# A change to a kernel

A Trainium2 kernel in Tile. Each change is traced through the code before it is run; then its result is given, and at the end why.

## The inputs

The reference program's inputs, by name, type and shape:

~~~text
L0_attn_u: float32 [2, 1024, 128]
L0_attn_W_in: float32 [772, 128]
L0_attn_conv_w: float32 [512, 4]
L0_attn_conv_b: float32 [512]
L0_attn_dt_bias: float32 [4]
L0_attn_A_log: float32 [4]
L0_attn_D: float32 [4]
L0_attn_norm_weight: float32 [256]
L0_attn_W_out: float32 [128, 256]
L0_ffn_w1: float32 [8, 128, 64]
L0_ffn_b1: float32 [8, 64]
L0_ffn_w2: float32 [8, 64, 128]
L0_ffn_b2: float32 [8, 128]
L0_ffn_centroids: float32 [8, 128]
L0_ffn_w_route: float32 [8, 128]
L1_attn_Wq: float32 [128, 128]
L1_attn_Wk: float32 [128, 128]
L1_attn_Wv: float32 [128, 128]
L1_attn_Wb: float32 [128]
L1_attn_ln_g: float32 [128]
L1_attn_ln_b: float32 [128]
L1_ffn_router_w: float32 [8, 128]
L1_ffn_experts_bias: float32 [8]
L1_ffn_w1: float32 [8, 128, 256]
L1_ffn_w3: float32 [8, 128, 256]
L1_ffn_w2: float32 [8, 256, 128]
L1_ffn_sw1: float32 [1, 128, 256]
L1_ffn_sw3: float32 [1, 128, 256]
L1_ffn_sw2: float32 [1, 256, 128]
L2_attn_ln_g: float32 [128]
L2_attn_ln_b: float32 [128]
L2_attn_w_qkv: float32 [128, 384]
L2_attn_b_qkv: float32 [384]
L2_attn_w_gate: float32 [128, 128]
L2_attn_b_gate: float32 [128]
L2_attn_w_proj: float32 [128, 128]
L2_attn_b_proj: float32 [128]
L2_ffn_norm1_w: float32 [128]
L2_ffn_Wq: float32 [128, 128]
L2_ffn_Wk: float32 [128, 32]
L2_ffn_Wv: float32 [128, 32]
L2_ffn_Wo: float32 [128, 128]
L2_ffn_norm2_w: float32 [128]
L2_ffn_router_w: float32 [128, 8]
L2_ffn_router_b: float32 [8]
L2_ffn_W1: float32 [8, 128, 512]
L2_ffn_b1: float32 [8, 512]
L2_ffn_W2: float32 [8, 128, 512]
L2_ffn_b2: float32 [8, 512]
L2_ffn_W3: float32 [8, 512, 128]
L2_ffn_b3: float32 [8, 128]
L3_attn_norm_w: float32 [128]
L3_attn_op_w: float32 [128, 128]
L3_attn_op_b: float32 [128]
L3_attn_f_in_w: float32 [514, 64]
L3_attn_f_conv_w: float32 [384, 4]
L3_attn_f_conv_b: float32 [384]
L3_attn_f_dt_bias: float32 [2]
L3_attn_f_A_log: float32 [2]
L3_attn_f_D: float32 [2]
L3_attn_f_gnorm_w: float32 [128]
L3_attn_f_outp_w: float32 [64, 128]
L3_attn_b_in_w: float32 [514, 64]
L3_attn_b_conv_w: float32 [384, 4]
L3_attn_b_conv_b: float32 [384]
L3_attn_b_dt_bias: float32 [2]
L3_attn_b_A_log: float32 [2]
L3_attn_b_D: float32 [2]
L3_attn_b_gnorm_w: float32 [128]
L3_attn_b_outp_w: float32 [64, 128]
L3_ffn_router_w: float32 [16, 128]
L3_ffn_router_bias: float32 [16]
L3_ffn_up_proj: float32 [16, 128, 64]
L3_ffn_gate_proj: float32 [16, 128, 64]
L3_ffn_down_proj: float32 [16, 64, 128]
L3_ffn_sh_gate: float32 [128, 128]
L3_ffn_sh_up: float32 [128, 128]
L3_ffn_sh_down: float32 [128, 128]
~~~

## The kernel

This version passes the check below. Parts that the changes do not touch are left out, as marked.

~~~python
from contextlib import ExitStack
import numpy as np
import concourse.bacc as bacc
import concourse.bass as bass
import concourse.tile as tile
from concourse import mybir
from concourse.bass_utils import run_bass_kernel_spmd
F32 = mybir.dt.float32
F32R = mybir.dt.float32r
I32 = mybir.dt.int32
AF = mybir.ActivationFunctionType
ALU = mybir.AluOpType
AX = mybir.AxisListType
PSUM = bass.MemoryType.PSUM
DRAM = bass.MemoryType.DRAM
P = 128
NB, SEQ = 2, 1024
T = NB * SEQ
NT = T // P
TPB = SEQ // P
G = 4
NG = NT // G
LATE = [b * NG // NB + n for n in range(NG // NB) for b in range(NB)]
# ... lines 24 to 77 left out
def pack_l0(i):
# ... lines 79 to 91 left out
    k.add("wr", np.asarray(i["L0_ffn_w_route"]).T)
    return k
def pack_e0(i):
# ... lines 95 to 98 left out
    copy = np.arange(32) // 8
    k.add("b2", np.tile(np.asarray(i["L0_ffn_b2"]), (4, 1)))
    k.add("glow", -(copy % 2).astype(np.float32)[:, None])
    k.add("blow", -(copy // 2).astype(np.float32)[:, None])
    spread = np.repeat(np.eye(8, dtype=np.float32), 64, axis=1)
    k.add("spread", np.tile(spread, (4, 1)) * (copy < 2)[:, None])
    return k
def pack_l1(i):
# ... lines 107 to 111 left out
    while b < P:
# ... lines 113 to 120 left out
    k.add("wr", np.asarray(i["L1_ffn_router_w"]).T)
    k.add("br", rows_to_all(i["L1_ffn_experts_bias"]))
# ... lines 123 to 126 left out
def pack_l2(i):
# ... lines 128 to 136 left out
    half = P // 2
    theta = f(1.0) / f(10000.0) ** (np.arange(half, dtype=f) / f(half))
    ang = np.arange(SEQ, dtype=f)[:, None] * theta[None, :].astype(f)
    ang = ang.astype(f).reshape(TPB, P, half).transpose(1, 0, 2)
# ... lines 141 to 159 left out
    k.add("wr", i["L2_ffn_router_w"])
    k.add("br", rows_to_all(i["L2_ffn_router_b"]))
# ... lines 162 to 173 left out
def pack_l3(i):
# ... lines 175 to 190 left out
    k.add("wr", np.asarray(i["L3_ffn_router_w"]).T)
    k.add("br", rows_to_all(i["L3_ffn_router_bias"]))
# ... lines 193 to 213 left out
class Kern:
    def __init__(self, tc, c):
        self.tc, self.nc, self.c = tc, tc.nc, c
        self.turn = 0
        self.table, self.users = None, []
    def phase(self, name):
        table = self.nc.scalar.preload_act_table_set(name)
        for op in self.users or [self.table] * (self.table is not None):
            self.behind(table, op)
        self.table, self.users = table, []
    def act(self, out, in_, func, **kw):
        op = self.nc.scalar.activation(out, in_, func, **kw)
        if self.table is not None:
# ... lines 227 to 239 left out
    def copy(self, out, in_):
        self.turn += 1
        if self.turn % 2:
            self.nc.scalar.copy(out, in_)
        else:
            self.nc.vector.tensor_copy(out, in_)
    def mm(self, out, lhsT, rhs, start=True, stop=True):
        self.nc.tensor.matmul(out, lhsT=lhsT, rhs=rhs, start=start, stop=stop)
    def to_feature_major(self, ps, src, dst, g):
# ... lines 249 to 251 left out
        self.copy(dst[:, g * G * P : (g + 1) * G * P], pt.rearrange("p a b -> p (a b)"))
# ... lines 253 to 277 left out
    def normalise(self, pool, ps, x, xn, xT, xs=None, ms=None):
        for g in range(NG):
            mv, rs = self.moments(pool, lambda j: x[:, g * G + j, :], G, 1e-5, "ln")
            if ms is not None:
# ... lines 282 to 285 left out
            if xs is not None:
# ... lines 287 to 307 left out
    def top2(self, pool, lg, E):
# ... lines 309 to 311 left out
        cur, found = lg, []
        both = pool.tile([P, 2, NT, E], F32, name="rhot", tag="rhot")
        for n in range(2):
            t = lambda s, w: pool.tile(w, F32, name=f"r{s}{n}", tag=f"r{s}{n}")
            m, hot, at = t("m", [P, NT]), both[:, n], t("at", [P, NT])
            nc.vector.tensor_reduce(m, cur, AX.X, ALU.max)
            nc.vector.tensor_tensor(hot, cur, m.unsqueeze(2).to_broadcast(big), ALU.is_equal)
            nc.vector.tensor_mul(hot, hot, rev)
            nc.vector.tensor_reduce(at, hot, AX.X, ALU.max)
# ... lines 321 to 327 left out
    def behind(self, op, first):
        self.tc.add_manual_dep(op.ins, first.ins.name, mybir.DependencyInfo(mybir.DependencyClass.NoSync, mybir.DependencyReason.SCHED_ONLY), reason="order")
# ... lines 330 to 341 left out
    def group_logits(self, ps, tag, lg, xT, g, w, bias, E):
        pl = ps.tile([P, G, E], F32, name="plg", tag=tag)
        for j in range(G):
            i = g * G + j
            self.mm(pl[:, j, :], xT[:, i * P : (i + 1) * P], w)
        self.nc.vector.tensor_add(grp(lg, g), pl, bias.unsqueeze(1).to_broadcast([P, G, E]))
    def logits(self, pool, ps, xT, w, bias, E):
# ... lines 349 to 351 left out
        lg = pool.tile([P, NT, E], F32, name="lg", tag="lg")
        self.nc.vector.tensor_add(lg, pl, bias.unsqueeze(1).to_broadcast([P, NT, E]))
        return lg
    def add_scaled(self, acc, i, out, w):
        self.nc.vector.scalar_tensor_tensor(acc[:, i, :], out, w, acc[:, i, :], ALU.mult, ALU.add)
class StateSpace:
    def __init__(self, K, pool, ps, parts):
        self.K, self.pool, self.ps, self.parts = K, pool, ps, parts
        for k, m in enumerate(parts):
            m["state"], m["halo"], m["front"], m["decay"], m["key"] = {}, {}, {}, {}, k
    def steps(self, dt):
        K, pool, ps, parts = self.K, self.pool, self.ps, self.parts
# ... lines 364 to 377 left out
        for k, m in enumerate(parts):
            na = m.get("rate")
            if na is None:
# ... lines 381 to 388 left out
    def stacked(self, units):
        K, ps = self.K, self.ps
# ... lines 391 to 393 left out
        for m, b, n in units:
# ... lines 395 to 397 left out
            l0 = (self.start(m, b, n) - b * TPB) * P
            near, far = (0, 2) if m["back"] else (2, 0)
            X = m["X"]
            made.append((m, xs, sz, [X[:, b, l0 + near : l0 + near + W], X[:, b, l0 + far : l0 + far + W]]))
# ... lines 402 to 418 left out
    def front(self, units, busy=False):
        nc, K, ps = self.K.nc, self.K, self.ps
# ... lines 421 to 435 left out
        for k in range(nx + 2):
# ... lines 437 to 440 left out
            for (m, xr, xs, sz, cols), px in zip(made, banks):
                base = 0 if m["back"] else 3
                nc.scalar.activation(xs[:, k, :], px, AF.Identity, bias=m["cb"][:, k : k + 1], scale=m["cw"][:, k, 3:4])
                K.copy(xr[:, k, base : base + W], px)
# ... lines 445 to 448 left out
        for (m, b, n), (_, xr, _, _, _) in zip(units, made):
            if n < TPB // G - 1:
# ... lines 451 to 461 left out
    def start(m, b, n):
        return b * TPB + (TPB // G - 1 - n if m["back"] else n) * G
    def decay(self, m, b, n, home, bufs, busy=False):
        K, ps = self.K, self.ps
# ... lines 466 to 472 left out
        bank = lambda name, shape=[P, W]: ps.tile(shape, F32, name=name, tag="ps")
# ... lines 474 to 493 left out
    def unit(self, m, b, n, busy=False):
        K, ps = self.K, self.ps
# ... lines 496 to 504 left out
        bank = lambda name, shape=[P, W]: ps.tile(shape, F32, name=name, tag="ps")
# ... lines 506 to 509 left out
        heads = lambda a: a.rearrange("p g (h q) -> p g h q", q=64)
        each = lambda a, k: a[:, i0 : i0 + G, 2 * k : 2 * k + 2].unsqueeze(3).to_broadcast([P, G, 2, 64])
        for k in range(nx + 1):
# ... lines 513 to 515 left out
            if k < nx:
                nc.vector.tensor_mul(heads(xdt[:, k]), heads(pt), each(m["dt"], k))
                pool.tensor_mul(heads(xst[:, k]), heads(xdt[:, k]), each(m["rest"], k))
            else:
                nc.scalar.copy(Bt, pt)
# ... lines 521 to 532 left out
        order = range(G - 1, -1, -1) if back else range(G)
        for a, j in enumerate(order):
            states.append((j, state))
            if n == TPB // G - 1 and a == G - 1:
# ... lines 537 to 540 left out
            for k in range(nx):
                if state is None:
                    nc.vector.tensor_copy(new[:, k, :], pst[:, k, :])
                    continue
                for h in range(2):
                    half = slice(64 * h, 64 * h + 64)
                    nc.vector.scalar_tensor_tensor(new[:, k, half], state[:, k, half], m["dec"][:, i0 + j, 2 * k + h : 2 * k + h + 1], pst[:, k, half], ALU.mult, ALU.add)
# ... lines 548 to 552 left out
        for k in range(nx):
            py = bank("py")
            for j in range(G):
                for h in range(2):
                    half = slice(64 * h, 64 * h + 64)
                    K.mm(py[half, j * P : (j + 1) * P], xdt[:, k, j, half], E[:, j, 2 * k + h, :])
            nc.vector.scalar_tensor_tensor(y[:, k, :], xs[:, k, :], m["D"][:, k : k + 1], py, ALU.mult, ALU.add)
            live = [(j, st) for j, st in states if st is not None]
# ... lines 561 to 582 left out
def together(*parts):
    live = list(parts)
    while live:
        live = [p for p in live if next(p, p) is not p]
def grp(a, g):
    return a[:, g * G : (g + 1) * G, :]
def layer0(K, x, xn, xT, w, e):
    nc, tc, c = K.nc, K.tc, K.c
    with ExitStack() as es:
        pa = es.enter_context(tc.tile_pool(name="a0", bufs=1))
        pf = es.enter_context(tc.tile_pool(name="f0", bufs=1))
        sa = es.enter_context(tc.tile_pool(name="sa0", bufs=5, space=PSUM))
        sf = es.enter_context(tc.tile_pool(name="sf0", bufs=3, space=PSUM))
        K.phase("sqrt_and_others")
        ms = pf.tile([P, NT], F32, name="ms")
        K.normalise(pf, sf, x, xn, xT, None, ms)
# ... lines 599 to 604 left out
        pcn = sf.tile([P, 8], F32, name="pcn", tag="ps")
        K.mm(pcn, cn, c["ident"][:8, :8])
        wr = pf.tile([P, 20], F32, name="wr")
        nc.vector.tensor_copy(wr[:, :8], pcn)
        nc.vector.tensor_copy(wr[:, 8:16], w["wr"])
        nc.vector.tensor_copy(wr[:, 16:], w["wdt"])
        pl = sf.tile([P, NT, 20], F32, name="pl", tag="ps")
        for i in range(NT):
            K.mm(pl[:, i, :], xT[:, i * P : (i + 1) * P], wr)
# ... lines 614 to 625 left out
        for n in range(TPB // G):
            space.front([(m, b, n) for b in range(NB)])
        K.phase("exp_and_others")
        space.steps(pl[:, :, 16:])
        together(*(space.decay(m, b, 0, pa, 2) for b in range(NB)))
# ... lines 631 to 634 left out
        lg = pf.tile(big, F32, name="lg")
        nc.vector.tensor_mul(lg, pl[:, :, :8], rn.unsqueeze(2).to_broadcast(big))
        nc.vector.tensor_add(lg, lg, pl[:, :, 8:16])
        m1, m2, _ = K.top2(pf, lg, 8)
        keep = pf.tile(big, F32, name="keep")
        gates = pf.tile(big, F32, name="gates")
        nc.vector.tensor_tensor(keep, lg, m2.unsqueeze(2).to_broadcast(big), ALU.is_ge)
        nc.vector.tensor_sub(gates, lg, m1.unsqueeze(2).to_broadcast(big))
# ... lines 643 to 646 left out
        nc.vector.tensor_reduce(gs, gates, AX.X, ALU.add)
# ... lines 648 to 656 left out
        nc.scalar.copy(high, e["b2"])
        nc.vector.scalar_tensor_tensor(b2, high.bitcast(F32), e["blow"], e["b2"], ALU.mult, ALU.add)
        acc = {}
        def experts(g):
            pt = sf.tile([32, G, P], F32, name="pgt", tag="ps")
# ... lines 662 to 664 left out
            nc.scalar.copy(high, pt)
            nc.vector.scalar_tensor_tensor(gT, high.bitcast(F32), e["glow"], pt, ALU.mult, ALU.add)
            hT = []
            for k in range(4):
                ph = sf.tile([P, 512], F32, name="ph", tag="ps")
                K.mm(ph, e["w1"][:, k * P : (k + 1) * P], xT[:, g * 512 : (g + 1) * 512])
                hT.append(pf.tile([P, 512], F32, name="hT", bufs=6))
                K.act(hT[k], ph, AF.Gelu, bias=e["b1"][:, k : k + 1])
                pg = sf.tile([P, 512], F32, name="pg", tag="ps")
                K.mm(pg, spread[:, k * P : (k + 1) * P], gT.rearrange("p a b -> p (a b)"))
                nc.vector.tensor_mul(hT[k], hT[k], pg)
            po = sf.tile([P, G, P], F32, name="po", tag="ps")
            for j in range(G):
                for k in range(4):
                    K.mm(po[:, j, :], hT[k][:, j * P : (j + 1) * P], e["w2"][:, k, :], k == 0, False)
                K.mm(po[:, j, :], gT[:, j, :], b2, False, True)
            acc[g] = grp(xn, g)
            K.copy(acc[g], po)
        for n in range(TPB // G):
            if n:
                K.phase("exp_and_others")
                together(*(space.decay(m, b, n, pa, 2) for b in range(NB)))
                K.phase("gelu_and_others")
            together(*(space.unit(m, b, n) for b in range(NB)))
            for g in LATE[n * NB : n * NB + NB]:
# ... lines 690 to 695 left out
        K.table, K.users = None, []
def layer1(K, x, xn, xT, w, inp):
    nc, tc, c = K.nc, K.tc, K.c
    four = [P, G, P]
    with ExitStack() as es:
        pa = es.enter_context(tc.tile_pool(name="a1", bufs=1))
        pg = es.enter_context(tc.tile_pool(name="g1", bufs=1))
        pf = es.enter_context(tc.tile_pool(name="f1", bufs=1))
        sa = es.enter_context(tc.tile_pool(name="sa1", bufs=4, space=PSUM))
        sf = es.enter_context(tc.tile_pool(name="sf1", bufs=4, space=PSUM))
        K.normalise(pf, sf, x, xn, xT, inp["lists"][0])
        with tc.tile_pool(name="r1", bufs=1) as pr:
            m1, m2, hot = K.top2(pr, K.logits(pr, sf, xT, w["wr"], w["br"], 8), 8)
            d = Dispatch(K, pf, pr, sf, hot, 8, P, inp["lists"])
# ... lines 710 to 716 left out
        def block(n0):
# ... lines 718 to 729 left out
            pt = sf.tile([P, 2, P], F32, name="pxb", tag="ps")[:, :m, :]
# ... lines 731 to 733 left out
            K.copy(xbT, pt)
            pgt = sf.tile([P, 2, 2, P], F32, name="pgb", tag="ps")[:, :m]
            put = sf.tile([P, 2, 2, P], F32, name="pub", tag="ps")[:, :m]
# ... lines 737 to 744 left out
            po = sf.tile([P, 2, P], F32, name="pob", tag="ps")[:, :m, :]
# ... lines 746 to 749 left out
            K.copy(yb, po)
# ... lines 751 to 758 left out
        def shared(g):
            rhs = xT[:, g * 512 : (g + 1) * 512]
            hT = pe.tile([P, 2, 512], F32, name="hT")
            for k in range(2):
                pgt = sf.tile([P, 512], F32, name="pgt", tag="ps")
                put = sf.tile([P, 512], F32, name="put", tag="ps")
# ... lines 765 to 768 left out
                nc.vector.tensor_mul(hT[:, k, :], sg, put)
            po = sf.tile(four, F32, name="po", tag="ps")
            for j in range(G):
                for k in range(2):
                    K.mm(po[:, j, :], hT[:, k, j * P : (j + 1) * P], t2[:, k, :], k == 0, k == 1)
            K.copy(grp(acc, g), po)
# ... lines 775 to 777 left out
        def delta(g, side):
# ... lines 779 to 805 left out
            for src, dst in ((kg, kT), (kb, kbT)):
# ... lines 807 to 809 left out
                K.copy(dst, pt)
# ... lines 811 to 815 left out
            K.copy(LT, pl)
# ... lines 817 to 823 left out
            for lv in range(7):
# ... lines 825 to 827 left out
                if lv == 0:
# ... lines 829 to 833 left out
                    K.copy(Tm, pt)
# ... lines 835 to 841 left out
                K.copy(U, pu)
# ... lines 843 to 860 left out
            K.copy(grp(WT, g), pt)
# ... lines 862 to 865 left out
            K.copy(grp(TV, g), pt)
        S = [None] * NB
        def scan(t):
            for b in range(NB):
                i = b * TPB + t
# ... lines 871 to 880 left out
                nc.scalar.copy(o[:, i, :], po)
                if t < TPB - 1:
# ... lines 883 to 895 left out
            nc.gpsimd.tensor_mul(grp(o, g), grp(o, g), w["g"].unsqueeze(1).to_broadcast(four))
            nc.gpsimd.tensor_add(grp(o, g), grp(o, g), w["b"].unsqueeze(1).to_broadcast(four))
        together(*(delta(g, b) for b, g in enumerate(LATE[:NB])))
        for n0 in range(0, d.n, 2):
            block(n0)
        for t in range(G):
            scan(t)
        together(*(delta(g, b) for b, g in enumerate(LATE[NB:])))
        for g in LATE[:NB]:
            close(g)
        for t in range(G, TPB):
            scan(t)
        for g in LATE[NB:]:
            close(g)
        for g in range(NG):
            shared(g)
        K.table, K.users = None, []
        for g in LATE:
            d.fetch(pe, acc, g, w12)
            K.act(grp(acc, g), grp(acc, g), AF.Silu)
            nc.vector.tensor_mul(grp(acc, g), grp(acc, g), grp(o, g))
            nc.vector.tensor_add(grp(x, g), grp(x, g), grp(acc, g))
def layer2(K, x, xn, xT, w, inp):
    nc, tc, c = K.nc, K.tc, K.c
    four = [P, G, P]
    flat = lambda a: a.rearrange("p a b -> p (a b)")
    with ExitStack() as es:
        keep = es.enter_context(tc.tile_pool(name="k2", bufs=1))
        s = keep.tile([P, NT, P], F32, name="s")
        h = keep.tile([P, NT, P], F32, name="h")
        hT = keep.tile([P, T], F32, name="hnT")
        rs = keep.tile([P, NT], F32, name="rs")
        lg = keep.tile([P, NT, 8], F32, name="lg")
        r2 = keep.tile([P, NT], F32, name="r2")
        normed = {}
        def norm(gs):
            for i in range(gs[0] * G, gs[-1] * G + G):
                K.sumsq(keep, rs[:, i : i + 1], h[:, i, :])
            at = slice(gs[0] * G, gs[-1] * G + G)
            K.powers(rs[:, at], rs[:, at], 1.0 / P, 1e-6)
            for g in gs:
                normed[g] = keep.tile(four, F32, name="hn", bufs=2)
                for j in range(G):
                    i = g * G + j
                    nc.vector.scalar_tensor_tensor(normed[g][:, j, :], h[:, i, :], rs[:, i : i + 1], w["n2"], ALU.mult, ALU.mult)
                nc.sync.dma_start(inp["lists"][0].rearrange("(i p) d -> p i d", p=P)[:, g * G : (g + 1) * G, :], normed[g])
        def hidden_columns(g, ps, tag):
            pt = ps.tile(four, F32, name="tp", tag=tag)
            for j in range(G):
                nc.tensor.transpose(pt[:, j, :], normed[g][:, j, :], c["ident"])
            K.copy(hT[:, g * G * P : (g + 1) * G * P], flat(pt))
        with ExitStack() as e1:
            pf = e1.enter_context(tc.tile_pool(name="f2", bufs=1))
            K.phase("sqrt_and_others")
            seqs = [Attention(K, pf, xn, w, h, b) for b in range(NB)]
            ms = keep.tile([P, NT], F32, name="ms")
            with tc.tile_pool(name="sn2", bufs=8, space=PSUM) as sn, tc.tile_pool(name="p2", bufs=1) as pp:
                n1 = w["n1"].rearrange("p (f two) -> p f two", two=2)
                turn = {}
                for n, a in (("cos", 0), ("sin", 0), ("cos", 1), ("sin", 1)):
                    turn[n, a] = pp.tile([P, TPB, 64], F32, name=f"{n}{a}")
                    nc.gpsimd.tensor_mul(turn[n, a], w[n], n1[:, :, a].unsqueeze(1).to_broadcast([P, TPB, 64]))
                K.normalise(pp, sn, x, xn, xT, None, ms)
                K.rsqrt(r2, ms, 1.0, 1e-5)
                for a in seqs:
                    a.prepare(pp, sn, ms, turn)
            for rate, log in inp["rates"]:
                nc.scalar.activation(rate, log, AF.Exp)
            pl = e1.enter_context(tc.tile_pool(name="l2", bufs=1))
            for a in seqs:
                a.loop = pl
            K.phase("natural_log_exp_and_others")
            with tc.manual_schedule(engines={mybir.EngineType.PE}):
                with ExitStack() as e3:
                    sm = e3.enter_context(tc.tile_pool(name="sm2", bufs=3, space=PSUM))
# ... lines 971 to 979 stand in the diff
        with ExitStack() as e2:
            pa = e2.enter_context(tc.tile_pool(name="a2", bufs=1))
# ... lines 982 to 991 stand in the diff
                w12 = K.pair_softmax(pf, K.lead(pf, m1, m2, d.last))
            pe = e2.enter_context(tc.tile_pool(name="e2", bufs=1))
            linear = linear_attention(K, pa, sa, xT, r2, w, s)
            turns = [0, 0, d.n // 2, d.n - 1]
            loaded = {}
            def load_rows(n):
                loaded[n] = pf.tile([P, 2, P], F32, name="xb", bufs=3)
                for r in range(2):
                    d.load(loaded[n][:, r, :], 2 * n + r)
            for n in range(d.n):
                for m in range(0 if n == 0 else n + 2, min(n + 3, d.n)):
                    load_rows(m)
                for _ in range(turns.count(n)):
                    next(linear)
                t = pf.tile([P, inp["rows"].shape[2]], F32, name="tw", bufs=3)
                d.weights(t, n, inp["rows"])
                xb = loaded.pop(n)
                pt = sf.tile([P, 2, P], F32, name="pxb", tag="ps")
                for r in range(2):
                    nc.tensor.transpose(pt[:, r, :], xb[:, r, :], c["ident"])
                xbT = pf.tile([P, 2 * P], F32, name="xbT", bufs=2)
                K.copy(xbT, flat(pt))
                hh = pe.tile([P, 4, 2 * P], F32, name="hh", bufs=2)
                for k0 in (0, 2):
                    p1 = sf.tile([P, 2, 2 * P], F32, name="p1", tag="ps")
                    p2 = sf.tile([P, 2, 2 * P], F32, name="p2", tag="ps")
                    for k in (k0, k0 + 1):
                        K.mm(p1[:, k - k0, :], t[:, k * P : (k + 1) * P], xbT)
                        K.mm(p2[:, k - k0, :], t[:, 512 + k * P : 512 + (k + 1) * P], xbT)
                        sg = pf.tile([P, 2 * P], F32, name="sg", bufs=3)
                        nc.scalar.activation(sg, p1[:, k - k0, :], AF.Silu, bias=t[:, 1536 + k : 1537 + k])
                        nc.vector.scalar_tensor_tensor(hh[:, k, :], p2[:, k - k0, :], t[:, 1540 + k : 1541 + k], sg, ALU.add, ALU.mult)
                po = sf.tile([P, 2, P], F32, name="po", tag="ps")
                for r in range(2):
                    for k in range(4):
                        K.mm(po[:, r, :], hh[:, k, r * P : (r + 1) * P], t[:, 1024 + k * P : 1024 + (k + 1) * P], k == 0, k == 3)
                yb = pf.tile([P, 2, P], F32, name="yb", bufs=3)
                nc.vector.tensor_add(yb, po, t[:, 1544:].unsqueeze(1).to_broadcast([P, 2, P]))
                for r in range(2):
                    d.store(yb[:, r, :], 2 * n + r)
            K.table, K.users = None, []
            for g in range(NG):
                d.fetch(pe, h, g, w12)
                K.act(grp(h, g), grp(h, g), AF.Silu)
                nc.vector.tensor_mul(grp(h, g), grp(h, g), grp(s, g))
                nc.vector.tensor_add(grp(x, g), grp(x, g), grp(h, g))
class Dispatch:
    def __init__(self, K, keep, pool, ps, chosen, E, R, lists, room=None):
        self.K, self.n, self.R, self.E = K, blocks_of(R, E), R, E
        self.xs, self.ys = lists
        self.out = []
        nc, tc, c = K.nc, K.tc, K.c
        big = [P, E, NT]
        flat = lambda a: a.rearrange("p a b -> p (a b)")
        turned = lambda a: a.rearrange("p e t -> p t e")
        tile = lambda n, shape, dt=F32: pool.tile(shape, dt, name="d" + n, tag="d" + n)
        less, ones, both = tile("lt", [P, P], F32R), tile("on", [P, P], F32R), tile("bo", big, F32R)
        nc.vector.tensor_scalar_mul(less, c["ge"], -1.0)
        nc.vector.tensor_copy(ones, c["ones"])
        nc.vector.tensor_add(turned(both), chosen[:, 0], chosen[:, 1])
        pr = ps.tile([P, 2, E, NT], F32, name="pr", tag="ps")
        K.mm(flat(pr[:, 0]), ones, flat(both))
        K.mm(flat(pr[:, 1]), less, flat(both))
        fresh = tile("fr", big)
        nc.gpsimd.memset(fresh, 1.0)
        nc.gpsimd.memset(fresh[:, :, 0], 0.0)
        cur = tile("cu", big)
        nc.vector.tensor_tensor_scan(flat(cur), flat(fresh), flat(pr[:, 0]), 0.0, ALU.mult, ALU.add)
        shape = [P, E, T // R]
        more = tile("mo", shape)
        marks = c["marks"].rearrange("p (a b) -> p a b", b=R // P)[:, :, 0]
        nc.vector.tensor_tensor(more, cur[:, :, NT - 1 :].to_broadcast(shape), marks.unsqueeze(1).to_broadcast(shape), ALU.is_gt)
        blocks, end, first = (tile(n, [P, E]) for n in ("bl", "en", "fi"))
        nc.vector.tensor_reduce(blocks, more, AX.X, ALU.add)
        nc.vector.tensor_tensor_scan(end, c["ones"][:, :E], blocks, 0.0, ALU.mult, ALU.add)
# ... lines 1067 to 1072 left out
        nc.vector.tensor_reduce(at, one, AX.X, ALU.add)
# ... lines 1074 to 1083 left out
        (where, tag, bufs, most), (there, its, more) = room or ((pool, "dhh", 1, T), (pool, "dla", 2))
        assert 2 * NT * wide <= most
# ... lines 1086 to 1088 left out
        for a in range(0, 2 * NT, some):
            if a % NT == 0:
                half = slice(a, a + NT)
                shape = [P, NT, wide]
                h = hot[:, half]
                nc.vector.tensor_tensor(h, c["count"][:, :wide].unsqueeze(1).to_broadcast(shape), digits[0][:, half].unsqueeze(2).to_broadcast(shape), ALU.is_equal)
                nc.vector.tensor_mul(h, h.bitcast(F32), c["slot"][:, half].unsqueeze(2).to_broadcast(shape))
# ... lines 1096 to 1100 left out
        self.to, self.of_token = (keep.tile([P, wide], I32, name=n) for n in ("dto", "dfrom"))
        nc.vector.tensor_scalar_add(self.to, pi, float(2 * T))
        nc.vector.tensor_scalar(self.of_token, self.to, T - 1, None, ALU.bitwise_and)
# ... lines 1104 to 1108 left out
        nc.vector.tensor_reduce(ex, past, AX.X, ALU.add)
# ... lines 1110 to 1117 left out
    def store(self, src, n):
        d = self.K.nc.gpsimd.indirect_dma_start(self.ys, bass.IndirectOffsetOnAxis(self.to[:, n : n + 1], 0), src, None, bounds_check=2 * T - 1, oob_is_err=False)
# ... lines 1120 to 1135 left out
def linear_attention(K, pa, sa, xT, r2, w, s):
# ... lines 1137 to 1143 left out
    nc.scalar.copy(bq[:, 384:], w["bqg"][:, 384:])
    nc.vector.tensor_scalar_mul(wq[:, :384], w["wqkv"], w["g"])
    nc.scalar.copy(wq[:, 384:], w["wg"])
    for g in range(NG):
        first = g % (NG // NB) == 0
        kvs = nc.vector if g < NG // NB else nc.gpsimd
# ... lines 1150 to 1172 left out
        nc.scalar.copy(qT, pt)
        ao = two("ao", four)
        for j in range(G):
# ... lines 1176 to 1191 left out
            nc.vector.tensor_reduce(nd, prod, AX.X, ALU.add)
# ... lines 1193 to 1195 left out
            if first or j < G - 1:
# ... lines 1197 to 1199 left out
                if first and j == 0:
                    nc.scalar.copy(new, psum)
# ... lines 1202 to 1207 left out
            nc.vector.reciprocal(nd[:, 128:], nd[:, 128:])
            nc.vector.tensor_mul(ao[:, j, :].rearrange("p (h m) -> p h m", m=8), nd[:, :128].rearrange("p (h m) -> p h m", m=8), nd[:, 128:].unsqueeze(2).to_broadcast([P, 16, 8]))
        pt = sa.tile(four, F32, name="pao", tag="ps")
        for j in range(G):
            nc.tensor.transpose(pt[:, j, :], ao[:, j, :], c["ident"])
        aT = two("aT", four)
        K.copy(aT, pt)
        pp = sa.tile(four, F32, name="pproj", tag="ps")
        for j in range(G):
            K.mm(pp[:, j, :], aT[:, j, :], w["wp"])
        nc.vector.tensor_add(grp(s, g), pp, w["bp"].unsqueeze(1).to_broadcast(four))
        yield
class Attention:
    def __init__(self, K, pf, xn, w, h, b):
        self.K, self.pf, self.xn, self.w, self.h, self.b = K, pf, xn, w, h, b
        self.mT, self.ao = {}, {}
    def parts(self, pp, dst, src, low):
        high = pp.tile([P, 512], F32R, name="high", tag="high", bufs=2)
        self.K.nc.scalar.copy(high, src)
        self.K.nc.vector.scalar_tensor_tensor(dst, high.bitcast(F32), low, src, ALU.mult, ALU.add)
    def prepare(self, pp, sc, ms, turn):
        K, pf, xn, w, b = self.K, self.pf, self.xn, self.w, self.b
        nc, c = K.nc, K.c
        four = [P, G, P]
        xrT = pp.tile([P, SEQ], F32, name="xrT", bufs=2)
        rs = pp.tile([P, TPB], F32, name="ars", bufs=2)
        for g in range(TPB // G):
            tiles = range(b * TPB + g * G, b * TPB + g * G + G)
            gr = rs[:, g * G : (g + 1) * G]
            K.rsqrt(gr, ms[:, tiles.start : tiles.stop], 1.0, 1e-6)
            xw = pp.tile(four, F32, name="xw", bufs=2)
            for j, i in enumerate(tiles):
                nc.scalar.activation(xw[:, j, :], xn[:, i, :], AF.Copy, scale=gr[:, j : j + 1])
            pair = xw.rearrange("p t (f two) -> p t f two", two=2)
            xe, xo = pair[:, :, :, 0], pair[:, :, :, 1]
            at = slice(g * G, g * G + G)
            cose, sine, coso, sino = (turn[n, a][:, at, :] for a in range(2) for n in ("cos", "sin"))
            xr = pp.tile(four, F32, name="xr", bufs=2)
            t2 = pp.tile([P, G, 64], F32, name="t2", bufs=2)
            t3 = pp.tile([P, G, 64], F32, name="t3", bufs=2)
            nc.gpsimd.tensor_mul(xr[:, :, :64], xe, cose)
            nc.gpsimd.tensor_mul(t2, xo, sino)
            nc.gpsimd.tensor_sub(xr[:, :, :64], xr[:, :, :64], t2)
            nc.gpsimd.tensor_mul(xr[:, :, 64:], xe, sine)
            nc.gpsimd.tensor_mul(t3, xo, coso)
            nc.gpsimd.tensor_add(xr[:, :, 64:], xr[:, :, 64:], t3)
            K.to_feature_major(sc, lambda i: xr[:, i % G, :], xrT, g)
        self.qT = qT = pf.tile([P, 4, SEQ], F32R, name="qT", bufs=2)
        self.kT = kT = pf.tile([P, SEQ], F32R, name="kT", bufs=2)
        self.va = va = pf.tile([P, TPB, 4, 32], F32, name="va", bufs=2)
        nc.gpsimd.memset(va, 0.0)
        nc.gpsimd.memset(va[:, :, :, 8], 1.0)
        for g in range(TPB // G):
            cols = slice(g * 512, (g + 1) * 512)
            pk = sc.tile([P, 512], F32, name="pk", tag="ps")
            K.mm(pk, w["wk"], xrT[:, cols])
            self.parts(pp, kT[:, cols], pk, w["klow"])
            for j in range(4):
                pq = sc.tile([P, 512], F32, name="pq", tag="ps")
                K.mm(pq, w["wq"][:, j, :], xrT[:, cols])
                self.parts(pp, qT[:, j, cols], pq, w["qlow"])
            pv = sc.tile([P, G, 32], F32, name="pv", tag="ps")
            for j in range(G):
                i = g * G + j
                K.mm(pv[:, j, :], xrT[:, i * P : (i + 1) * P], w["wv"])
            nc.vector.tensor_copy(va[:, g * G : (g + 1) * G, :, :8], pv.rearrange("p t (g d) -> p t g d", d=8))
    def banks(self, sb):
        out = [(sb * P, P, 0, 4, g, True) for g in range(4)]
        for a in range(0, sb * P, 512):
            m = min(512, sb * P - a)
            k = min(4, 1 << (512 // m).bit_length() - 1)
            out += [(a, m, j, k, g, False) for j in range(0, 4, k) for g in range(4)]
        return out
    def maxima(self, sb, shared, sm):
        K, pf, qT, kT = self.K, self.pf, self.qT, self.kT
# ... lines 1283 to 1289 stand in the diff
        def bank(a, m, j, k, g, masked):
            tile = []
            def mask():
                tile.append(sm.tile([P, 512], F32, name="pm", tag="pm"))
                K.mm(tile[0], shared["ident"], shared["nge"], True, False)
            def scores():
                if not masked:
                    tile.append(sm.tile([P, 512], F32, name="pm", tag="pm"))
                rows = slice(32 * g, 32 * g + 32)
# ... lines 1299 to 1305 stand in the diff
            for n in range(1, len(starts)):
                new = pf.tile([P, 4, 4], F32, name="top", bufs=2)
                nc.vector.tensor_max(new, top, mx[:, n])
                top = new
            top = top.rearrange("p g j -> p j g")
            m = mp.rearrange("p j (g r) -> p j g r", r=32)
            nc.vector.tensor_scalar_mul(m[:, :, :, 0], top, -1.0)
            nc.vector.scalar_tensor_tensor(m[:, :, :, 1], top, -1.0, m[:, :, :, 0].bitcast(F32), ALU.mult, ALU.subtract)
        def turn():
            pt = sm.tile(four, F32, name="pmt", tag="pm")
            for j in range(4):
                K.mm(pt[:, j, :], mp[:, j, :], shared["ident"])
            self.mT[sb] = pf.tile(four, F32R, name="mT", bufs=4)
            nc.scalar.copy(self.mT[sb], pt)
        return [bank(*b) for b in banks if b[-1]], [bank(*b) for b in banks if not b[-1]], largest, turn
    def weights(self, sb, tb, shared, sc):
        K, qT, kT = self.K, self.qT, self.kT
        scale = float(np.float32(1.0) / np.sqrt(np.float32(8.0)))
        now = slice(sb * P, (sb + 1) * P)
        pair = [P, 2, 4, P]
        psc = [sc.tile(pair, F32, name="psc", tag="ps") for _ in range(2)]
        bank = lambda g: psc[g // 2][:, g % 2]
        rows = lambda g: slice(32 * g, 32 * g + 32)
        if tb == sb:
            for g in range(4):
                K.mm(bank(g), shared["ident"], shared["nle"], True, False)
        yield
        for g in range(4):
            K.mm(bank(g), kT[rows(g), tb * P : (tb + 1) * P], qT[rows(g), :, now], tb < sb, False)
        for g in range(4):
            K.mm(bank(g), shared["ones"][rows(g), :], self.mT[sb][rows(g), :, :], False, True)
        self.pr = []
        for ps in psc:
            pr = self.loop.tile(pair, F32, name="pr", bufs=4)
            K.act(pr, ps, AF.Exp, scale=scale)
            self.pr += [pr[:, 0], pr[:, 1]]
    def values(self, sb, tb, prs, so):
        if tb == 0:
            self.po = so.tile([P, 4, P], F32, name="pat", tag="pat")
        for g, pr in enumerate(prs):
            self.K.mm(self.po[32 * g : 32 * g + 32], self.va[:, tb, g, :], pr, tb == 0, tb == sb)
        if tb == sb:
            self.ao[sb] = self.loop.tile([P, 4, P], F32, name="ao", bufs=3)
            self.K.copy(self.ao[sb], self.po)
    def close(self, sb, sm):
        K, pf, w = self.K, self.pf, self.w
        nc, c = K.nc, K.c
        i = self.b * TPB + sb
        at = pf.tile([P, P], F32, name="at", bufs=2)
        aT = pf.tile([P, P], F32, name="aT", bufs=2)
        def first():
            pt = sm.tile([P, G, P], F32, name="pat2", tag="pm")
            for j in range(4):
                nc.tensor.transpose(pt[:, j, :], self.ao[sb][:, j, :], c["ident"])
            hv = pt.rearrange("p j (g r) -> p g j r", r=32)
            rec = pf.tile([P, 4, 4], F32, name="rec", bufs=2)
            nc.vector.reciprocal(rec, hv[:, :, :, 8])
            nc.vector.tensor_mul(at.rearrange("p (g j d) -> p g j d", j=4, d=8), hv[:, :, :, :8], rec.unsqueeze(3).to_broadcast([P, 4, 4, 8]))
        def second():
            pt = sm.tile([P, P], F32, name="patT", tag="pm")
            nc.tensor.transpose(pt, at, c["ident"])
            nc.scalar.copy(aT, pt)
        def third():
            ph = sm.tile([P, P], F32, name="pho", tag="pm")
            K.mm(ph, aT, w["wo"])
            nc.vector.tensor_add(self.h[:, i, :], ph, self.xn[:, i, :])
        return first, second, third
def softmax_attention(K, pf, sm, sc, so, seqs, fill):
    nc, c = K.nc, K.c
    four = [P, G, P]
    shared = {n: pf.tile(s, F32R, name=n + "R") for n, s in (("ident", [P, P]), ("ones", [P, P]), ("nge", four), ("nle", four))}
    nc.vector.tensor_copy(shared["ident"], c["ident"])
    nc.vector.tensor_copy(shared["ones"], c["ones"])
# ... lines 1379 to 1387 stand in the diff
    for n, (b, sb) in enumerate(tiles):
        plan.append(dict(zip(("masked", "plain", "largest", "turn"), seqs[b].maxima(sb, shared, sm))))
        plan[-1]["due"] = first[n] - (2 if n < 3 else 3)
    later = {}
    for s, part in fill:
        later.setdefault(s, []).append(part)
    def take(kind, s, most):
        want = left = 0
        for p in plan:
            left += len(p[kind])
            if left:
                want = max(want, -(-left // max(1, p["due"] - s + 1)))
        out = []
        while len(out) < min(want, most):
            p = next(p for p in plan if p[kind])
            out.append(p[kind].pop(0))
        for n, p in enumerate(plan):
            if p["largest"] and not p["masked"] and not p["plain"]:
                ready.append((n, p))
        return out
    ready = []
    def run(parts):
        for t in parts:
            if isinstance(t, dict):
                t["turn"]()
                t["turn"] = None
            else:
                t()
    def whole(units):
        for full, _ in units:
            if full:
                full()
    def rows(units):
        live = [r() for _, r in units]
        while live:
# ... lines 1423 to 1430 stand in the diff
        ready.clear()
    def phase(units):
        for a in range(0, len(units), 3):
            whole(units[a : a + 3])
            rows(units[a : a + 3])
    for s in range(-4, 0):
        run(later.pop(s, ()))
        phase(take("masked", s, 99))
        phase(take("plain", s, 99))
        finish(s)
    last = None
    for s, (b, sb, tb) in enumerate(steps):
        A = seqs[b]
        before = take("masked", s, 3)
        after = take("plain", s, 6)
        run(later.pop(s, ()))
        room = 3 - len(before)
        extra = after[3:]
        after = after[:3]
        before += extra[:room]
        after += extra[room:]
        whole(before)
        w = A.weights(sb, tb, shared, sc)
        next(w)
        rows(before)
        next(w, None)
        rows(after[:3])
        rows(after[3:])
        finish(s)
        if last:
            last()
        def last(A=A, s=s, sb=sb, tb=tb, prs=A.pr):
            A.values(sb, tb, prs, so)
            if tb == sb:
                for n, part in enumerate(A.close(sb, sm)):
                    later.setdefault(s + 3 + n, []).append(part)
    last()
    for s in sorted(later):
        run(later[s])
def layer3(K, x, xn, xT, w, inp, out):
    nc, tc, c = K.nc, K.tc, K.c
    four = [P, G, P]
    with ExitStack() as es:
        pa = es.enter_context(tc.tile_pool(name="a3", bufs=1))
        pf = es.enter_context(tc.tile_pool(name="f3", bufs=1))
        sa = es.enter_context(tc.tile_pool(name="sa3", bufs=4, space=PSUM))
        sf = es.enter_context(tc.tile_pool(name="sf3", bufs=3, space=PSUM))
        K.phase("sqrt_and_others")
        t3 = tc.tile_pool(name="t3", bufs=1)
        tmp = t3.__enter__()
        w3 = inp["load"](tmp)
        X = [pa.tile([P, NB, SEQ + 2], F32, name=f"X{d}") for d in "fb"]
        nc.gpsimd.memset(X[0][:, :, :3], 0.0)
        nc.gpsimd.memset(X[1][:, :, SEQ - 1 :], 0.0)
        wst = []
        for n, dr in enumerate("fb"):
            wst.append(pa.tile([P, 2, 384], F32, name=dr + "wst"))
            nc.gpsimd.tensor_mul(wst[n], w3[dr + "cw"], w3[dr + "wx"].unsqueeze(1).to_broadcast([P, 2, 384]))
            nc.vector.tensor_scalar_mul(wst[n], wst[n], w3[dr + "n"])
        wz = pa.tile([P, P], F32, name="wzn")
        nc.vector.tensor_scalar_mul(wz, w["wz"], w["nw"])
        wr = pa.tile([P, 20], F32, name="wrn")
        nc.vector.tensor_copy(wr[:, :16], w["wr"])
        nc.vector.tensor_scalar_mul(wr[:, 16:], w["wdt"], w["nw"])
        rs = pa.tile([P, NT], F32, name="ars")
        pl = sf.tile([P, NT, 20], F32, name="plg", tag="ps")
        for g in range(NG):
            mv, r = K.moments(pf, lambda j: x[:, g * G + j, :], G, 1e-5, "ln")
            for j in range(G):
                i = g * G + j
                nc.vector.tensor_scalar(xn[:, i, :], x[:, i, :], mv[:, j, 0:1], r[:, j : j + 1], ALU.subtract, ALU.mult)
            gr = rs[:, g * G : (g + 1) * G]
            K.mean_squares(gr, mv, r)
            K.rsqrt(gr, gr, 1.0, 1e-5)
            xw = tmp.tile([P, G, 192], F32, name="xw", bufs=2)
# ... lines 1506 to 1509 left out
            K.to_feature_major(sf, lambda i: xn[:, i, :], xT, g)
            b, l0 = g * G // TPB, g * G % TPB * P
            for swap in range(2):
# ... lines 1513 to 1517 left out
                if swap:
                    m = min(512, SEQ - 1 - l0)
                    K.copy(X[0][64:, b, l0 + 3 : l0 + 3 + m], down[:, :m])
                    m = 0 if l0 else 1
                    K.copy(X[1][:64, b, l0 + m - 1 : l0 + 511], up[:, m:])
                else:
                    K.copy(X[0][:64, b, l0 + 2 : l0 + 514], up)
                    K.copy(X[1][64:, b, l0 : l0 + 512], down)
            for i in range(g * G, g * G + G):
                K.mm(pl[:, i, :], xT[:, i * P : (i + 1) * P], wr)
        t3.__exit__(None, None, None)
        we = inp["experts"](pf)
        with tc.tile_pool(name="r3", bufs=1) as pr:
            lg = pr.tile([P, NT, 16], F32, name="lg")
            nc.vector.tensor_add(lg, pl[:, :, :16], w["br"].unsqueeze(1).to_broadcast([P, NT, 16]))
            m1, m2, hot = K.top2(pr, lg, 16)
# ... lines 1534 to 1540 left out
        s0 = xn
        for g in range(NG):
            nc.gpsimd.tensor_add(grp(s0, g), grp(xn, g), w["opb"].unsqueeze(1).to_broadcast(four))
        def gated(i, po, r):
            nc.vector.scalar_tensor_tensor(s0[:, i, :], po, r, s0[:, i, :], ALU.mult, ALU.add)
        parts = []
        for n, dr in enumerate("fb"):
# ... lines 1548 to 1552 left out
            parts.append(dict(H=2, back=n == 1, X=X[n], wz=wz, wx=wst[n], cb=w[dr + "cb"], dt_bias=w[dr + "dt_bias"], A_log=w[dr + "A_log"], D=w[dr + "D"], rate=inp["rates"][dr], wo=wo, out=gated))
        space = StateSpace(K, pa, sa, parts)
        pairs = [[(m, b, n) for m in parts] for b in range(NB) for n in range(TPB // G)]
# ... lines 1556 to 1566 left out
        for g in range(NG):
            pt = sf.tile([16, G, P], F32, name="pgt", tag="ps")
            for j in range(G):
                nc.tensor.transpose(pt[:, j, :], weights[:, g * G + j, :], c["ident"])
            gT = pf.tile([P, 512], F32, name="hT", bufs=4)[:16]
            K.copy(gT, pt.rearrange("p a b -> p (a b)"))
# ... lines 1573 to 1578 left out
        def experts(g):
# ... lines 1580 to 1586 left out
            po = sf.tile([P, 512], F32, name="psh", tag="po", bufs=1)
            for k in range(9):
                wg, wu, wd = (we["gate"][:, k, :], we["up"][:, k, :], we["down"][:, k, :]) if k < 8 else (w["sg"], w["su"], w["sd"])
                pgt = sf.tile([P, 512], F32, name="pgt", tag="ps")
                put = sf.tile([P, 512], F32, name="put", tag="ps")
                K.mm(pgt, wg, rhs)
                K.mm(put, wu, rhs)
                hT = pf.tile([P, 512], F32, name="hT", bufs=4)
                K.act(hT, pgt, AF.Silu)
                nc.vector.tensor_mul(hT, hT, put)
                if k < 8:
                    nc.gpsimd.tensor_mul(hT, hT, gb[k // 2][:, k % 2, :])
                K.mm(po, wd, hT, k == 0, k == 8)
# ... lines 1600 to 1603 left out
        for g in range(NG):
            together(experts(g))
        for g in range(NG):
            pt = sf.tile(four, F32, name="pacc", tag="ps")
# ... lines 1608 to 1610 left out
            nc.vector.tensor_mul(grp(s0, g), grp(s0, g), pt)
            nc.vector.tensor_add(grp(x, g), grp(x, g), grp(s0, g))
            nc.sync.dma_start(out[:, g * G : (g + 1) * G, :], grp(x, g))
def build(tc, io, packs):
    nc = tc.nc
    with ExitStack() as ctx:
# ... lines 1617 to 1619 left out
        for g in range(NG):
# ... lines 1621 to 1623 left out
        def load(into, n, by=nc.scalar):
            t = into.tile([P, packs[n].n], F32, name="w_" + n)
            by.dma_start(t, io[n])
            return View(t, packs[n])
        K = Kern(tc, load(pool, "c"))
# ... lines 1629 to 1632 left out
        with tc.tile_pool(name="const0", bufs=1) as pool0:
# ... lines 1634 to 1639 left out
        with tc.tile_pool(name="const2", bufs=1) as pool0:
# ... lines 1641 to 1645 left out
def kernel(**inputs):
# ... lines 1647 to 1655 left out
    io["out"] = nc.dram_tensor("out", (NB, SEQ, P), F32, kind="ExternalOutput").ap()
# ... lines 1657 to 1660 left out
~~~

## The check

Each version is built for the chip and then run in the instruction-level simulator with its race detector on. The run must end, and the outputs must be finite and agree with the reference within bounds. A version can fail by a data race, a semaphore race, a deadlock, NaN or inf, wrong values, a read of memory that it has not written, or a refusal by the build. The simulator fills memory that was never written with NaN and refuses most reads of bytes that still belong to an earlier tile. Tile gives a tile its slot at its first write; tiles of one tag take their slots in the order in which the code first writes them, while other ready work may be reordered; a deadlock over slots is found when the kernel is built.

## Change 1, to the kernel above

~~~diff
--- before.py
+++ after.py
@@ -971,9 +971,9 @@
                     sc = e3.enter_context(tc.tile_pool(name="sc2", bufs=2, space=PSUM))
                     so = e3.enter_context(tc.tile_pool(name="so2", bufs=1, space=PSUM))
                     half = TPB * (TPB + 1) // 2
-                    mid = half + G * (G + 1) // 2
-                    routed = [(half + 6, lambda: norm([0, 1])), (mid + 6, lambda: norm([2]))]
-                    for g, s0 in ((0, half + 9), (1, half + 11), (2, mid + 9)):
+                    mid = TPB * (TPB + 1) - G * (G + 1) // 2
+                    routed = [(half + 6, lambda: norm([0, 1])), (mid + 6, lambda: norm([3]))]
+                    for g, s0 in ((0, half + 9), (1, half + 11), (3, mid + 9)):
                         routed.append((s0, lambda g=g: hidden_columns(g, sm, "pm")))
                         routed.append((s0 + 3, lambda g=g: K.group_logits(sm, "pm", lg, hT, g, w["wr"], w["br"], 8)))
                     softmax_attention(K, pf, sm, sc, so, seqs, routed)
@@ -982,10 +982,10 @@
             pf = e2.enter_context(tc.tile_pool(name="m2", bufs=1))
             sa = e2.enter_context(tc.tile_pool(name="sa2", bufs=3, space=PSUM))
             sf = e2.enter_context(tc.tile_pool(name="sf2", bufs=5, space=PSUM))
-            norm([NG - 1])
+            norm([2])
             K.table, K.users = None, []
-            hidden_columns(NG - 1, sf, "ps")
-            K.group_logits(sf, "ps", lg, hT, NG - 1, w["wr"], w["br"], 8)
+            hidden_columns(2, sf, "ps")
+            K.group_logits(sf, "ps", lg, hT, 2, w["wr"], w["br"], 8)
             with tc.tile_pool(name="r2", bufs=1) as pr:
                 m1, m2, hot = K.top2(pr, lg, 8)
                 d = Dispatch(K, pf, pr, sf, hot, 8, 2 * P, inp["lists"])
@@ -1283,7 +1283,7 @@
         nc = K.nc
         four = [P, G, P]
         now = slice(sb * P, (sb + 1) * P)
-        mp = shared["mp"][(self.b * TPB + sb) % 4]
+        mp = shared["mp"][shared["order"].index((self.b, sb)) % 4]
         banks = self.banks(sb)
         starts = sorted({a for a, *_ in banks})
         mx = pf.tile([P, len(starts), 4, 4], F32, name=f"mx{len(starts)}", bufs=3)
@@ -1299,7 +1299,22 @@
                 for jj in range(k):
                     K.mm(tile[0][:, jj * m : (jj + 1) * m], qT[rows, j + jj, now], kT[rows, a : a + m], not masked, jj == k - 1 or not masked)
                     yield
-                nc.vector.tensor_reduce(mx[:, starts.index(a), g, j : j + k], tile[0][:, : k * m].rearrange("p (j m) -> p j m", m=m), AX.X, ALU.max)
+                heads = lambda a: a[:, : k * m].rearrange("p (j m) -> p j m", m=m)
+                into = mx[:, starts.index(a), g, j : j + k]
+                shared["turn"] += 1
+                if shared["turn"] % 4:
+                    nc.vector.tensor_reduce(into, heads(tile[0]), AX.X, ALU.max)
+                    return
+                moved = self.loop.tile([P, 512], F32, name="pmc", bufs=3)
+                nc.scalar.copy(moved[:, : k * m], tile[0][:, : k * m])
+                left, n = heads(moved), m
+                while n > 1:
+                    half = n // 2
+                    to = left[:, :, :half] if n > 3 or n % 2 else into.unsqueeze(2)
+                    nc.gpsimd.tensor_max(to, left[:, :, :half], left[:, :, half : 2 * half])
+                    if n % 2:
+                        nc.gpsimd.tensor_max(into.unsqueeze(2), left[:, :, :1], left[:, :, 2:3])
+                    n = half
             return (mask if masked else None), scores
         def largest():
             top = mx[:, 0]
@@ -1379,9 +1394,10 @@
     for n in ("nge", "nle"):
         nc.vector.tensor_copy(shared[n], seqs[0].w[n].unsqueeze(1).to_broadcast(four))
     shared["mp"] = [pf.tile(four, F32R, name=f"mp{n}") for n in range(4)]
+    shared["turn"] = 0
     for t in shared["mp"]:
         nc.vector.memset(t.bitcast(F32), 0.0)
-    tiles = [(b, sb) for b in range(NB) for sb in range(TPB)]
+    tiles = shared["order"] = [(b, TPB - 1 - n if b else n) for b in range(NB) for n in range(TPB)]
     steps = [(b, sb, tb) for b, sb in tiles for tb in range(sb + 1)]
     first = [steps.index((b, sb, 0)) for b, sb in tiles]
     plan = []
@@ -1423,8 +1439,7 @@
             live = [r for r in live if next(r, r) is not r]
     def finish(s):
         for n, p in ready:
-            if p["largest"]:
-                assert n < 4 or plan[n - 4]["turn"] is None
+            if p["largest"] and (n < 4 or plan[n - 4]["turn"] is None):
                 p["largest"]()
                 p["largest"] = None
                 later.setdefault(max(s + 1, first[n] - 1), []).append(p)
~~~

### Trace

1. The diff, hunk by hunk.
 - Routing: `mid` goes from 46 to 62. Group 3 is normed inside the loop in place of group 2 (tags "hn" and "pm").
 - After the loop, `norm([2])`, `hidden_columns(2, ...)` and `group_logits(... 2 ...)` replace the group NG-1 calls.
 - `maxima`: `mp` is indexed by place in `shared["order"]`.
 - `scores`: every fourth reduction becomes an ACT copy from the "pm" bank to a new SBUF tile `pmc` (3 bufs, 2 KiB per partition each), followed by GpSimd `tensor_max` halvings into `mx`.
 - `softmax_attention`: `shared["turn"]` is added, and the second sequence is walked sb = 7..0.
 - `finish`: the assert becomes a deferral condition.

2. Routing. TPB is 8, so `half` is 36. Second-sequence first steps are sb7 36, sb6 44, sb5 51, sb4 57, sb3 62, sb2 66, sb1 69, sb0 71. Group 3 is tiles 12..15, which is sb 4..7. Its last step is 61, and its close parts sit at 64, 65 and 66. `norm([3])` is at 68, `hidden_columns` at 71 and `group_logits` at 74, drained by `for s in sorted(later)`. Group 2 closes at 76, before `norm([2])` after the loop. Tag "hn" is written in the order g0, g1, g3, g2 over 2 slots; g0 is read at 45 and g1 at 47, both before step 68. This closes.

3. `mp` index. `order.index((b, sb))` is the plan number n, so n % 4 rotates as `finish` assumes. `shared["order"]` is set before `seqs[b].maxima(...)` runs. The old `(b*TPB+sb) % 4` would disagree with the new order, so the change is consistent.

4. `finish`. Could a deferred plan be lost by `ready.clear()`? `take` re-adds each plan with `p["largest"]` and empty lists on every call, and it is called at every step. Plan 15 has no plain units and waits for the turn of plan 11 at step 56, then runs. Its own turn is at 70. This closes.

5. The halving chain. m = 128 goes 128, 64, ..., 4, 2: at n = 4 `to` is `left`, at n = 2 it is `into.unsqueeze(2)`. m = 384 goes down to 3: `left[0] = max(left[0], left[1])`, then `into` takes max with `left[:, :, 2:3]`. m = 256 and 512 behave like 128. Values are right. GpSimd reads and writes only `moved` and `mx`, both SBUF; the Trainium skill's PSUM page bars GpSimd from PSUM, and ACT does that read. `self.loop` is set before the loop. `moved` is read only in the columns `: k * m` that ACT wrote.

6. Slots of `mx`. Does the new order keep `name=f"mx{len(starts)}", bufs=3` safe? `starts` has 1 entry for sb 0, 2 for sb 1..4 and 3 for sb 5..7. By plan number: mx1 holds n0, n15; mx2 holds n1, n2, n3, n4, n11, n12, n13, n14; mx3 holds n5..n10. A slot is taken at the first reduction into the tile and freed after that plan's `largest()`. The schedule must be run by hand.
 The dues (`first[n]` minus 2 or 3) for n0..n15 are -2, -1, 1, 3, 7, 12, 18, 25, 33, 41, 48, 54, 59, 63, 66, 68.

7. Masked units, 4 per plan. At s = -4 the ratios are 4/3, 8/4, 12/6, 16/8, 20/12, ..., so `want` is 2. It stays 2 through s = 3, where plan 3's last 2 units fall in one step; 16 are done. From s = 4 the count done before step s is 12+s. Plan 4 gives (8-s)/(8-s) = 1, plan 7 (20-s)/(26-s), plan 15 (52-s)/(69-s): every ratio is at most 1, and the ceiling makes it exactly 1 while units remain. So 13+s masked units are done after step s. Plan n's masked units are taken at s = 4n-12 to 4n-9: n8 20..23, n10 28..31, n11 32..35, n12 36..39, n13 40..43, n14 44..47.

8. Plain units. `banks` gives 0, 4, 8, 16, 16, 20, 24, 32 for sb 0..7. Cumulative by plan: 0, 4, 12, 28, 44, 64, 88, 120, 152, 176, 196, 212, 228, 236, 240, 240. At s = -4 the largest ceilings are 28/8, 120/30 and 152/38, so 4 per step. Plan 7's ratio stays exactly 4 to s = 25 (120 done), and plan 8's to s = 33 (152 done). At s = 34, 24/8 = 3, 44/15 and 76/26 round to 3, so 3 per step; 176 are done after s = 41, 182 after 43, 194 after 47. Plan 10 ends at 196, so plan 11's plain units start only in step 48 or later, and cannot end before about step 53.

9. mx3 under this schedule. n8 first writes at 20, and n5 (64 plain) had its `largest` at 11. n9 writes at 24, n6 (88) finished at 17. n10 writes at 28, n7 (120) finished at 25. This tag closes, with 3 steps to spare.

10. mx2 under this schedule. By step 43 the reductions of n11, n12 and n13 have taken all three slots; n4's was long free. None of those three has had `largest()`, since that needs their `plain` lists empty. At step 44 the first masked reduction of n14 needs a fourth slot, which becomes free only at `largest` of n11, after n11's plain matmuls.

11. Can PE pass on to those matmuls while n14's reductions wait? `tc.manual_schedule(engines={mybir.EngineType.PE})` keeps PE in written order, and the "pm" pool `sm` has `bufs=3`. Each masked unit holds a "pm" bank from `mask()` until its reduction has read it.
 Does the new ACT copy release that bank? It does so only when `shared["turn"] % 4` is 0. Reductions through s = 43 number 56 + 182 = 238. At s = 44 the masked unit is the only entry in `before` (3 plain units give no `extra`), so it takes turn 239. Each step adds 1 + 3, so the next ones take 243, 247 and 251: all are 3 mod 4. All four go to `nc.vector.tensor_reduce(into, ...)` and keep their bank.

12. Steps 44, 45 and 46 thus leave three "pm" banks held by reductions waiting for n11's mx2 slot. The plain units of step 46 then need a bank, and PE cannot advance. n11's plain matmuls lie behind them, and they alone lead to `largest` of n11. That is a closed cycle: mx2 slot, n11's maxima, PE order, pm bank, n14's reduction, mx2 slot. Reordering on VectorE cannot help, as the missing matmuls are on the ordered PE queue.

13. Does the old order disagree with this count? There sb 1..4 of the second sequence were n9..n12, with dues 34, 36, 39, 43. n12's masked units at 1 per step begin at 36, and n9's `largest` is due by 34. The old order fits in three slots; the reversal is what puts long plans ahead of short ones while masked units still run ahead.

14. Remaining: `pmc` adds 6 KiB per partition to pool l2; the total cannot be formed from the printed lines.

15. The cycle on mx2 against pm holds on every schedule, because the step counts are fixed in Python and PE order is fixed. It should be met when the kernel is built, before any simulated value. Space is a lesser possibility. The forecast is a deadlock.

Verdict before the run: it deadlocks (chance of passing: 4 in 100).

### Result

The version was refused by the build.

~~~text
AssertionError: tensor_tensor on nc.gpsimd: max with in0 dt.float32, in1 dt.float32 and out dt.float32 has no Pool-engine datapath: with a floating-point out the Pool engine runs only pow, or add, subtract and mult on floating-point inputs (neuron-cc: NCC_IBIR766 "the Pool engine only supports pow/add/subtract/mult for float TensorTensor", or NCC_IXCG966 / NCC_IXCG083 when in0 is a 32- or 64-bit integer); use nc.vector.tensor_tensor
  line 1454, in softmax_attention: phase(take("plain", s, 99))
  line 1450, in phase: rows(units[a : a + 3])
  line 1439, in rows: live = [r for r in live if next(r, r) is not r]
  line 1314, in scores: nc.gpsimd.tensor_max(to, left[:, :, :half], left[:, :, half : 2 * half])
~~~

## Trying a fix

The message refuses `tensor_max` with float32 inputs and output on `nc.gpsimd`: the Pool engine has no datapath for a float max in a `tensor_tensor`. The call is the first halving in `scores`, line 1314, which change 1 added for turns divisible by 4. At s = -4 two masked units take turns 1 and 2, so the second plain unit takes turn 4, matching the frame `phase(take("plain", s, 99))`. The odd-width `tensor_max` is the same slip. Step 5 checked memory and values only.
A repair needs an engine that has this max. VectorE can reduce the SBUF copy `moved` at once, and the ACT copy still frees the "pm" bank early; add, subtract and mult on Pool give no plain max.
Steps 10 to 12 found a second fault, hidden so far: n11 to n14 hold four `mx2` tiles against `bufs=3`. The reversed order needs a fourth slot.

~~~diff
--- before.py
+++ after.py
@@ -1287,5 +1287,5 @@
         banks = self.banks(sb)
         starts = sorted({a for a, *_ in banks})
-        mx = pf.tile([P, len(starts), 4, 4], F32, name=f"mx{len(starts)}", bufs=3)
+        mx = pf.tile([P, len(starts), 4, 4], F32, name=f"mx{len(starts)}", bufs=4)
         def bank(a, m, j, k, g, masked):
             tile = []
@@ -1308,12 +1308,5 @@
                 moved = self.loop.tile([P, 512], F32, name="pmc", bufs=3)
                 nc.scalar.copy(moved[:, : k * m], tile[0][:, : k * m])
-                left, n = heads(moved), m
-                while n > 1:
-                    half = n // 2
-                    to = left[:, :, :half] if n > 3 or n % 2 else into.unsqueeze(2)
-                    nc.gpsimd.tensor_max(to, left[:, :, :half], left[:, :, half : 2 * half])
-                    if n % 2:
-                        nc.gpsimd.tensor_max(into.unsqueeze(2), left[:, :, :1], left[:, :, 2:3])
-                    n = half
+                nc.vector.tensor_reduce(into, heads(moved), AX.X, ALU.max)
             return (mask if masked else None), scores
         def largest():
~~~

Both Pool calls are gone, and the same kind of VectorE reduction already serves the other turns. Four `mx2` slots hold n11 to n14; n11's `largest` comes near step 53, and n15 uses `mx1`. The extra slots cost at most 64 + 128 + 192 bytes per partition before padding. The main risk is space: `pmc` adds 6 KiB to pool l2, and the total is not printed. A missed order in the reversed walk is a lesser one. Chance of passing: 77 in 100.

The patched version passed the check.

The passing run confirms that a VectorE max on `moved` is accepted and that the whole version, reversed walk and new routing included, meets the check; the patched version was not run on a chip. The patch cures the refusal but gives up the Pool share of the reductions. Reading `tile[0]` directly would do too, without the ACT copy. No run had the reversed walk and accepted reductions together with `bufs=3`, so the deadlock at `bufs=3` is counted, not proven.

## Why change 1 failed

The rule that decides the case comes from the build's message: with a floating-point output, a `tensor_tensor` on the Pool engine runs only pow, or add, subtract and mult on floating-point inputs, so it has no max. Before the change, `nc.vector.tensor_reduce` took every one of these maxima straight from its "pm" bank, so no Pool instruction stood on this path.

On a chip. The build refuses this version, so no program exists and nothing reaches a chip.

The trace in hindsight. Step 5 went wrong. It closed the halving chain after testing memory and arithmetic, and did not ask whether the operation exists on that engine for that dtype. The printed code names all three facts: `nc.gpsimd`, `tensor_max`, `F32`. The engine-selection table of the Trainium skill's GPSIMD Engine Reference lists elementwise max as merely slower there, which sits badly with the message.

Step 15 ranked the deadlock first, but an operand assertion fires as the instruction is emitted, before any slot scheduling.

The counts of steps 7 to 12 recount correctly: plan 14 needs a fourth `mx2` slot at s = 44, while plan 11's plain units have not begun. That deadlock is likely real, but no run shows it. The patched version keeps the order and has `bufs=4`, so plan 14 gets its slot.

To carry over. When a change moves an operation to `nc.gpsimd`, check that the Pool engine runs that ALU op in that instruction for its input and output dtypes, and not only that its operands lie in SBUF; a `tensor_tensor` with float `max` is refused.
